# Row-sum accumulation of two short attention blocks per unit moved from the Scalar engine's activation to a Vector engine reduction

A Trainium2 kernel in raw Bass, reviewed for correctness before it was run.

## The reference

~~~python
import numpy as np
import jax
import jax.numpy as jnp
def _softmax(x, axis=-1):
    return jax.nn.softmax(x, axis=axis)
def _gelu(x):
    return jax.nn.gelu(x, approximate=True)
def _silu(x):
    return jax.nn.silu(x)
def _sigmoid(x):
    return jax.nn.sigmoid(x)
def _layernorm(x, axis=-1, eps=1e-05):
    m = jnp.mean(x, axis=axis, keepdims=True)
    v = jnp.var(x, axis=axis, keepdims=True)
    return (x - m) / jnp.sqrt(v + eps)
def _scatter_add(tgt, idx, src, axis=0):
    return tgt.at[idx].add(src)
def _segment_sum(src, seg, n):
    return jax.ops.segment_sum(src, seg, n)
kernel_name = 'mk_seq_postln_d1_jaxref_r4_2a0948'
def setup_inputs(seed: int=0):
    np.random.seed(seed)
    _w = jnp.asarray
    def _L0_attn_setup():
        import jax, jax.numpy as jnp
        import numpy as np
        N_EMBD = 256
        N_HEAD = 16
        HEAD_DIM = N_EMBD // N_HEAD
        ROPE_BASE = 10000.0
        def _apply_rotary(x, cos, sin):
            x1, x2 = (x[..., 0::2], x[..., 1::2])
            return jnp.concatenate([x1 * cos - x2 * sin, x1 * sin + x2 * cos], axis=-1)
        key = jax.random.key(seed)
        k1, k2, k3, k4 = jax.random.split(key, 4)
        B, T, C = (4, 256, N_EMBD)
        x = jax.random.normal(k1, (B, T, C), dtype=jnp.float32)
        Wqkv = jax.random.normal(k2, (C, 3 * C), dtype=jnp.float32) * (1.0 / np.sqrt(C))
        Wproj = jax.random.normal(k3, (C, C), dtype=jnp.float32) * (1.0 / np.sqrt(C))
        cascade_w = jnp.ones((N_HEAD - 1,), dtype=jnp.float32) * 0.1
        return {'x': x, 'Wqkv': Wqkv, 'Wproj': Wproj, 'cascade_w': cascade_w}
    _L0_attn_in = _L0_attn_setup()
    def _L0_ffn_setup():
        import jax, jax.numpy as jnp
        import numpy as np
        B, S, H, I, E = (2, 1024, 256, 128, 8)
        key = jax.random.key(seed)
        ks = jax.random.split(key, 5)
        scale_h = 1.0 / np.sqrt(H)
        scale_i = 1.0 / np.sqrt(I)
        return {'hidden_states': jax.random.normal(ks[0], (B, S, H), dtype=jnp.float32), 'gate_w': jax.random.normal(ks[1], (E, H), dtype=jnp.float32) * scale_h, 'w_gate': jax.random.normal(ks[2], (E, I, H), dtype=jnp.float32) * scale_h, 'w_up': jax.random.normal(ks[3], (E, I, H), dtype=jnp.float32) * scale_h, 'w_down': jax.random.normal(ks[4], (E, H, I), dtype=jnp.float32) * scale_i}
    _L0_ffn_in = _L0_ffn_setup()
    _d = {'L0_attn_x': _L0_attn_in['x'], 'L0_attn_Wqkv': _L0_attn_in['Wqkv'], 'L0_attn_Wproj': _L0_attn_in['Wproj'], 'L0_attn_cascade_w': _L0_attn_in['cascade_w'], 'L0_ffn_gate_w': _L0_ffn_in['gate_w'], 'L0_ffn_w_gate': _L0_ffn_in['w_gate'], 'L0_ffn_w_up': _L0_ffn_in['w_up'], 'L0_ffn_w_down': _L0_ffn_in['w_down']}
    _x0 = _d['L0_attn_x']
    _d['L0_attn_x'] = jax.random.normal(jax.random.fold_in(jax.random.key(seed), 1), (16, 1024, 256), dtype=_x0.dtype)
    del _x0
    return _d
def reference(L0_attn_x, L0_attn_Wqkv, L0_attn_Wproj, L0_attn_cascade_w, L0_ffn_gate_w, L0_ffn_w_gate, L0_ffn_w_up, L0_ffn_w_down):
    def _L0_attn_ref(x, Wqkv, Wproj, cascade_w):
        import jax, jax.numpy as jnp
        import numpy as np
        N_EMBD = 256
        N_HEAD = 16
        HEAD_DIM = N_EMBD // N_HEAD
        ROPE_BASE = 10000.0
        def _apply_rotary(x, cos, sin):
            x1, x2 = (x[..., 0::2], x[..., 1::2])
            return jnp.concatenate([x1 * cos - x2 * sin, x1 * sin + x2 * cos], axis=-1)
        B, T, C = x.shape
        H, hd = (N_HEAD, HEAD_DIM)
        qkv = x @ Wqkv
        q, k, v = jnp.split(qkv, 3, axis=-1)
        q = q.reshape(B, T, H, hd).transpose(0, 2, 1, 3)
        k = k.reshape(B, T, H, hd).transpose(0, 2, 1, 3)
        v = v.reshape(B, T, H, hd).transpose(0, 2, 1, 3)
        inv_freq = 1.0 / ROPE_BASE ** (jnp.arange(0, hd, 2, dtype=jnp.float32) / hd)
        t = jnp.arange(T, dtype=jnp.float32)
        causal = jnp.triu(jnp.ones((T, T), dtype=bool), k=1)
        scale = 1.0 / np.sqrt(hd)
        head_outputs = []
        cascade_bias = None
        for i in range(H):
            freq_scale = ROPE_BASE ** (i / H)
            freqs = jnp.outer(t, inv_freq * freq_scale)
            cos, sin = (jnp.cos(freqs), jnp.sin(freqs))
            q_rot = _apply_rotary(q[:, i], cos, sin)
            k_rot = _apply_rotary(k[:, i], cos, sin)
            att = jnp.einsum('btd,bsd->bts', q_rot, k_rot) * scale
            if cascade_bias is not None:
                att = att + cascade_w[i - 1] * cascade_bias
            att = jnp.where(causal, -jnp.inf, att)
            att = jax.nn.softmax(att, axis=-1)
            out_i = jnp.einsum('bts,bsd->btd', att, v[:, i])
            head_outputs.append(out_i)
            cascade_bias = jnp.mean(att, axis=1, keepdims=True)
        out = jnp.concatenate(head_outputs, axis=-1)
        return out @ Wproj
    def _L0_ffn_ref(hidden_states, gate_w, w_gate, w_up, w_down):
        import jax, jax.numpy as jnp
        import numpy as np
        B, S, H, I, E = (2, 1024, 256, 128, 8)
        b, s, h = hidden_states.shape
        x = hidden_states.reshape(-1, h)
        logits = x @ gate_w.T
        top_v = jnp.max(logits, axis=-1)
        sel = jnp.argmax(logits, axis=-1)
        rw = jax.nn.sigmoid(top_v)
        out = jnp.zeros_like(x)
        n_exp = gate_w.shape[0]
        for e in range(n_exp):
            mask = (sel == e).astype(x.dtype)
            xs = x * (rw * mask)[:, None]
            g = xs @ w_gate[e].T
            u = xs @ w_up[e].T
            out = out + u * jax.nn.silu(g) @ w_down[e].T
        return out.reshape(b, s, h)
    x = L0_attn_x
    x = _layernorm(x + _L0_attn_ref(x, L0_attn_Wqkv, L0_attn_Wproj, L0_attn_cascade_w), axis=-1)
    x = _layernorm(x + _L0_ffn_ref(x, L0_ffn_gate_w, L0_ffn_w_gate, L0_ffn_w_up, L0_ffn_w_down), axis=-1)
    return x
_drawn_inputs = setup_inputs
def setup_inputs(seed=0):
    import zlib
    import numpy as np
    out = dict(_drawn_inputs(seed))
    spreads = {'L0_attn_cascade_w': (0.10000000149011612, 0.2)}
    factors = {}
    for name, (base, spread) in spreads.items():
        noise = np.random.default_rng([zlib.crc32(name.encode()), seed]).standard_normal(out[name].shape)
        drawn = base * np.exp(spread * noise) if base else spread * noise
        out[name] = jnp.asarray(drawn.astype(out[name].dtype))
    for name, factor in factors.items():
        out[name] = (out[name] * factor).astype(out[name].dtype)
    return out
~~~

## The kernel before

This version passed the check below.

Parts that the change does not touch are left out, as marked.

~~~python
import numpy as np
import concourse.bass as bass
from concourse import mybir
F32 = mybir.dt.float32
BF16 = mybir.dt.bfloat16
I32 = mybir.dt.int32
ALU = mybir.AluOpType
EXP = mybir.ActivationFunctionType.Exp
TANH = mybir.ActivationFunctionType.Tanh
COPY = mybir.ActivationFunctionType.Copy
IDENTITY = mybir.ActivationFunctionType.Identity
AX = mybir.AxisListType
P = 128
MASKED = -1e30
BIG = 3e38
class Line:
    def __init__(self, engine):
        self.e, self.passed = engine, {}
    def wait_ge(self, sem, value):
        if value > self.passed.get(id(sem), 0):
            self.passed[id(sem)] = value
            self.e.wait_ge(sem, value)
# ... lines 23 to 29 left out
def block_kernel(nc, x, xt, wqkv, wproj, cascade, gate, experts, ident_d, identb_d, mask_d, window_d, prefix_d,
                 cos_d, sin_d, tile_no_d, expert_no_d, row_no_d, block_no_d, iota_d, zeros_d, out):
    from contextlib import ExitStack
    B, T, C = xt.shape[0], xt.shape[2], xt.shape[1]
    NH = 16
    HD = C // NH
    TB = T // P
    KT = C // P
    HPT = P // HD
    SLOTS = 4
    GROUPS = B // SLOTS
    UNITS = B * NH
    BLOCKS = UNITS * TB
    SPAN = HPT * SLOTS
    ROUNDS = GROUPS * KT
    NPART = 3
    PRODUCTS = 6
    ROWS_QK = PRODUCTS * HD
    ROWS_A = ROWS_QK + NPART
    NSHIFT = NPART + 2
    ROWS_B = ROWS_A + NSHIFT
    TURNED = (NPART + NSHIFT) * TB
    Q_PARTS = (0, 0, 0, 1, 1, 2)
    K_PARTS = (0, 1, 2, 0, 1, 0)
    SCALE = HD ** -0.5
    E = experts.shape[0] // P
    I = P
    WROW = experts.shape[1]
    GTOK = SLOTS * T
    GBLK = GTOK // P
    TILES = GBLK + E - 1
    NTOK = B * T
    ROW = C + 1
    EPS = 1e-5
    LN2 = 0.6931471805599453
    WB = 512
    STRIP = 32
    TURN_AT = 3
    QUADS = SLOTS * TB // 4
    BATCH = 2
    NET = 4
    NPARTS = 3
    NEG = 4
    TWO_ONES = float(np.array([0x3f803f80], np.uint32).view(np.float32)[0])
    SWAP = [i ^ 1 for i in range(32)]
# ... lines 75 to 84 left out
    A_ORDER = [0, 7, 1, 6, 2, 5, 3, 4]
    B_ORDER = [0, 7, 1, 6, 2, 5, 3, 4]
    A_LONG = [(i + 1) * P for i in A_ORDER]
    B_LONG = [(TB - j) * P for j in B_ORDER]
# ... lines 89 to 95 left out
    LAST_FIN = (0, 1, 0, 1, 4, 2, 3, 5)
    FIN = {g: 2 if g < GROUPS - 1 else 6 for g in range(GROUPS)}
    def finisher_no(g, q):
        return q % 2 if g < GROUPS - 1 else LAST_FIN[q]
    RUN = {g: 4 if g < GROUPS - 1 else 8 for g in range(GROUPS)}
# ... lines 101 to 111 left out
    GPSIMD = (0, 3)
    LAG = 5
# ... lines 114 to 141 left out
    ROUTE_OPS = 14
    HOT = 4
# ... lines 144 to 174 left out
    PE_KINDS = {"qk_a", "qk_b", "v_a", "v_b", "f_pa", "f_pb", "f_t", "f_gate", "f_turn", "r_count", "r_sum", "t_turn", "t_gu",
                "t_down"}
    PE_PLACES = (1,2,0,1,0,1,1,2)
# ... lines 178 to 319 left out
    TILE_OF = {(g, j): (j % RUN[g], j // RUN[g]) for g in range(GROUPS) for j in range(TILES)}
    ctx = ExitStack()
    with ctx:
        def sb(name, shape, dt=F32):
            return ctx.enter_context(nc.sbuf_tensor(name, shape, dt))
        def pb(name, shape, dt=F32):
            return ctx.enter_context(nc.psum_tensor(name, shape, dt))
        def signal(name):
            return ctx.enter_context(nc.semaphore(name))
        qk_parts = nc.dram_tensor("qk_parts", [2, NPART, C, B, T], BF16).ap()
        head_out = nc.dram_tensor("head_out", [GROUPS, TB // 2, NH, HD, SLOTS, 2 * P], F32).ap()
        x2_rows = [nc.dram_tensor(f"x2_rows{g}", [GTOK, ROW], F32).ap() for g in range(GROUPS)]
# ... lines 332 to 347 left out
        A_RING, B_RING = ring_places(A_LONG, NEG), ring_places(B_LONG, NET)
# ... lines 349 to 389 left out
        NORM_COLS = 6 + 2 + 3 + 1
        FINISHER_COLS = KT * WB + 4 * ROW + 4 * NORM_COLS + 4 * (2 * E + 2)
        RUNNER_COLS = 2 * ROW + 2 * C + 2 * P + WROW + BATCH * (C + NORM_COLS)
# ... lines 393 to 421 left out
        finishers += [Finisher(name, stack[:, :, :, :].rearrange("p a b c -> p (a b c)").bitcast(F32))
                      for name, stack in (("q", q_stack), ("k", k_stack))]
        finishers += [Finisher("fa", att_a[:, 0:FINISHER_COLS]), Finisher("ft", att_t[:, 0:FINISHER_COLS])]
        runners = [Runner(f"r{i}") for i in range(4)]
        runners += [Runner(f"v{i}", v_cols[:, i * RUNNER_COLS:(i + 1) * RUNNER_COLS]) for i in range(3)]
        runners.append(Runner("a", att_a[:, 0:RUNNER_COLS]))
        FIN_OF, fin_jobs = {}, {f: [] for f in range(6)}
        for g in range(GROUPS):
            for q in range(QUADS):
                f = finisher_no(g, q)
                fin_jobs[f].append(g * QUADS + q)
                FIN_OF[g * QUADS + q] = (f, len(fin_jobs[f]))
        run_jobs = {r: [] for r in range(8)}
        for g in range(GROUPS):
            for j in range(TILES):
                run_jobs[j % RUN[g]].append((g, j))
        RUN_NO = {n: k for r in run_jobs for k, n in enumerate(run_jobs[r])}
        XS, xs_used = {}, {}
        gathers = {}
        for r in run_jobs:
            for n in run_jobs[r]:
                b = TILE_OF[n][1] % 2
                xs_used.setdefault((r, b), []).append(n)
                gathers[n] = len(xs_used[r, b])
                XS[n] = (b, xs_used[r, b][-2] if gathers[n] > 1 else None)
        BATCH_OF, batch_lists = {}, {}
        for g in range(GROUPS):
            for r in range(RUN[g]):
                tiles = list(range(r, TILES, RUN[g]))
                for m in range(0, len(tiles), BATCH):
                    b = (g, tuple(tiles[m:m + BATCH]))
                    batch_lists.setdefault(r, []).append(b)
                    for j in b[1]:
                        BATCH_OF[g, j] = (b, batch_lists[r][-2] if len(batch_lists[r]) > 1 else None)
        def runner_of(n):
            return runners[TILE_OF[n][0]]
# ... lines 458 to 468 left out
        in_tile = sb("in_tile", [P, GBLK])
        of_tile = sb("of_tile", [P, GBLK])
        row_hot = sb("row_hot", [P, 2, HOT, P], BF16)
        tile_hot = sb("tile_hot", [P, GBLK, 2, TILES], BF16)
        at_least = sb("at_least", [P, TILES, E])
        tile_e = sb("tile_e", [P, TILES])
        weight_id = sb("weight_id", [P, TILES], I32)
        found = sb("found", [P, 2, TILES])
        number = sb("number", [P, 2, TILES])
        out_id = sb("out_id", [P, TILES], I32)
        in_id = sb("in_id", [P, TILES], I32)
        of_token = sb("of_token", [P, 3, TILES], I32)
        scores = pb("scores", [P, 5 * WB])
        pv = pb("pv", [P, 2 * P])
        side = pb("side", [P, 2, WB])
        def bank_ap(b):
            return side[:, b, :] if b < 2 else scores[:, (b - 2) * WB:(b - 1) * WB]
        s_loaded, s_w_qkv = signal("s_loaded"), signal("s_w_qkv")
        s_set_up = signal("s_set_up")
        s_a_filled, s_b_filled = signal("s_a_filled"), signal("s_b_filled")
        s_max = signal("s_max")
        s_exp_a, s_exp_b = signal("s_exp_a"), signal("s_exp_b")
        s_pv = signal("s_pv")
        s_guess, s_eguess = signal("s_guess"), signal("s_eguess")
        s_shifted, s_biased = signal("s_shifted"), signal("s_biased")
        s_small = signal("s_small")
        s_oev = signal("s_oev")
        s_hout = [signal(f"s_hout{i}") for i in range(2)]
        s_last = [signal(f"s_last{i}") for i in range(SLOTS)]
        s_stack = [signal(f"s_stack{i}") for i in range(2)]
        s_first = [signal(f"s_first{i}") for i in range(SLOTS)]
        s_shift = [signal(f"s_shift{i}") for i in range(SLOTS)]
        s_bias = [[signal(f"s_bias{i}_{j}") for j in range(SLOTS)] for i in range(2)]
        s_rows, s_rows_out = signal("s_rows"), signal("s_rows_out")
        s_parts = [signal(f"s_parts{i}") for i in range(NPARTS)]
        s_tables = signal("s_tables")
        s_xt = [signal(f"s_xt{i}") for i in range(2)]
        s_dve, s_pool = signal("s_dve"), signal("s_pool")
        KINDS = ("qk_b", "qk_turn", "qk_sin", "qk_first", "qk_less", "qk_second", "qk_third", "v_b", "v_move",
                 "f_pb", "f_add", "f_aggr", "f_root", "f_newton", "f_norm", "f_t", "f_tm", "f_gate", "f_across", "f_turn", "f_logit", "f_cand",
                 "f_chance", "f_hot", "f_weigh",
                 "r_count", "r_copy", "r_weights", "r_hot", "r_sum", "r_take", "r_ids",
                 "t_scale", "t_turn", "t_turned", "t_gu", "t_tanh", "t_up",
                 "t_down", "t_add", "t_aggr", "t_root", "t_newton", "t_norm")
        s = {kind: signal(f"s_{kind}") for kind in KINDS}
        ALL_LOADED = 16 * 13
        READY = 6
        CASCADE = 7
        DONE_PV = BLOCKS
        def wait_bank(pe, before):
            if before is None:
                return
            kind, key = before
            if kind == "rows":
                pe.wait_ge(s_rows_out, key)
            elif kind == "attention":
                pe.wait_ge(s_exp_b, BLOCKS)
                pe.wait_ge(s_max, BLOCKS)
            else:
                pe.wait_ge(s[kind], nth[kind, key])
        def where(stage, p):
            width = (A_LONG if stage == "a" else B_LONG)[p]
            if stage == "a":
                base = (4 if p % 2 == 0 else 0) * WB
            else:
                base = (2 if p % 2 == 0 else 4) * WB
            return base, base + width
        FILL_ORDER = [[("a", 0), ("a", 1), ("b", 1), ("b", 2)], [("a", 2), ("a", 3)], [("b", 3), ("b", 4)], [("a", 4), ("a", 5)],
                      [("b", 5), ("b", 6)], [("a", 6), ("a", 7)], [("b", 7)], [("next", 0)]]
        TAKE_ORDER = [[0, 1], [2, 3], [], [4, 5], [], [6, 7], [], []]
        VALUE_ORDER = {0: [(3, 6)], 1: [(3, 7)], 2: [(2, 0)], 3: [(2, 1)], 4: [(2, 2), (2, 3)], 5: [], 6: [(2, 4), (2, 5)], 7: []}
        def tensor_program(engine):
            pe = Line(engine)
            def fill_a(x_, p):
                u = x_
                _, h, slot = coords(u)
                hh = head(u)
                qs, ks = q_stack[:, h % 2, slot, :], k_stack[:, h % 2, slot, :]
                base, end = where("a", p)
                i = A_ORDER[p]
                if p == 0:
                    if u == 0:
                        pe.wait_ge(s["qk_turn"], 16)
                        pe.wait_ge(s["v_move"], 8)
                        pe.wait_ge(s_loaded, ALL_LOADED)
                        pe.wait_ge(s_set_up, READY)
                    if hh == 0:
                        pe.wait_ge(s_first[slot], 192)
                    else:
                        pe.wait_ge(s_stack[h % 2], 192 * (hh // 2 + h % 2))
                    pe.wait_ge(s_bias[h % 2][slot], 16 * (hh // 2 + 1))
                pe.wait_ge(s_max, blocks_done(u, p - 2))
                if p % 2 == 0:
# ... lines 562 to 584 left out
            def att_v(u, p):
                k, j = u * TB + p, B_ORDER[p]
                group, h, slot = coords(u)
                r = group * KT + h // HPT
                par, col, ring = r % 2, (h % HPT) * HD, p % NET
                pe.wait_ge(s_exp_b, k + 1)
                if p == 0:
                    pe.wait_ge(s["v_move"], nth["v_move", 2 * (r * SLOTS + slot) + 1])
                    pe.wait_ge(s_oev, u)
                w = att_t[:, B_RING[ring]:B_RING[ring] + B_LONG[p]].rearrange("p (n c) -> p n c", c=P)
                lhsT = v_sb[:, par, slot, j * P + col:j * P + col + 2 * HD]
                for c in range(P // STRIP):
# ... lines 597 to 600 left out
            for st in steps:
                x_, i = st.x, st.i
                if x_ is not None:
                    for n, (which, block) in enumerate(FILL_ORDER[i]):
                        if which == "a" and x_ < UNITS:
                            fill_a(x_, block)
                        if which == "b" and 0 <= x_ - 2 < UNITS:
# ... lines 608 to 720 left out
                                made = engine.matmul(room[:, two * P:(two + 1) * P], r.w_gu[:, k, two, :],
                                                     r.xwT[:, k * P:(k + 1) * P], start=(k == 0), stop=(k == KT - 1))
                        made.then_inc(s["t_gu"], 1)
                    elif kind == "t_down":
                        r = runner_of(n)
                        pe.wait_ge(s["t_up"], nth["t_up", n])
                        wait_bank(pe, stage.before)
                        engine.matmul(room[:, 0:C], r.hiddenT, r.w_down, start=True, stop=True).then_inc(s["t_down"], 1)
        def load_x(line, engine, n):
            r, slot = divmod(n, SLOTS)
            k, was = x_room(n)[0], x_before(n)
            if was >= 0:
                line.wait_ge(s["v_b"], nth["v_b", 2 * was + 1])
                line.wait_ge(s["qk_b"], nth["qk_b", 4 * was + 3])
            engine.dma_start(xT[k], xt[r // KT * SLOTS + slot].rearrange("(k p) t -> p k t", p=P)).then_inc(s_xt[k], 16)
        def scalar_program(engine):
            act = Line(engine)
            def exp_a(u, p):
                n, ring, i = u % 2, A_RING[p % NEG], A_ORDER[p]
                taken = att_a[:, ring:ring + A_LONG[p]]
                act.wait_ge(s_max, blocks_done(u, p))
                engine.activation(taken, taken, EXP, scale=-1.0, bias=neg_max[:, n, i:i + 1],
                                  accum_out=row_sum[:, n, i:i + 1]).then_inc(s_exp_a, 1)
            def exp_b(u, p):
                n, ring, k, j = u % 2, B_RING[p % NET], u * TB + p, B_ORDER[p]
                base, end = where("b", p)
                if p == 0 and u >= 2:
                    act.wait_ge(s_biased, biased_count(u - 2))
                if u == 0:
                    act.wait_ge(s["qk_sin"], 4 * SLOTS)
                act.wait_ge(s_pv, k - NET + 1)
                act.wait_ge(s_b_filled, k + 1)
                engine.activation(att_t[:, ring:ring + end - base], scores[:, base:end], EXP,
                                  accum_out=col_sum[:, n, j:j + 1]).then_inc(s_exp_b, 1)
            for t, st in enumerate(steps):
                x_, i = st.x, st.i
                if x_ is not None:
                    for which in ("b", "a"):
                        if which == "a" and x_ < UNITS:
                            exp_a(x_, i)
                        if which == "b" and 0 <= x_ - 2 < UNITS:
                            exp_b(x_ - 2, i)
                    if i == 0 and 0 <= x_ - 1 < UNITS:
                        act.wait_ge(s_guess, x_)
                        act.wait_ge(s_shifted, x_ - 1)
                        engine.activation(egl[:, :], guess[:, :], EXP, scale=-1.0).then_inc(s_eguess, 1)
                for stage in st.stages:
                    kind, n = stage.kind, stage.key
                    room = bank_ap(stage.bank) if stage.bank is not None else None
                    if kind == "qk_first" and t < PROLOGUE:
                        act.wait_ge(s["qk_sin"], nth["qk_sin", n])
                        act.wait_ge(s_parts[n % NPARTS], 16 * (n // NPARTS))
                        engine.activation(parts[:, n % NPARTS, 0, :], rotated[:, n % 2, :], COPY,
                                          scale=SCALE if n // 2 % 2 == 0 else 1.0).then_inc(s["qk_first"], 1)
                    elif kind == "qk_second" and t < PROLOGUE:
                        act.wait_ge(s["qk_less"], nth["qk_less", n])
# ... lines 777 to 786 left out
                    elif kind == "f_chance":
                        f = finishers[FIN_OF[n][0]]
                        act.wait_ge(s["f_cand"], nth["f_cand", n])
                        engine.activation(f.top[:, :], f.top[:, :], EXP, scale=-1.0).then_inc(s["f_chance"], 1)
                    elif kind == "f_tm" and t >= TAIL:
                        q, k = n
# ... lines 793 to 796 left out
                    elif kind == "f_norm" and t >= TAIL:
                        f = finishers[FIN_OF[n][0]]
                        act.wait_ge(s["f_newton"], nth["f_newton", n])
                        for j in range(4):
                            made = engine.activation(f.x2[:, j, 0:C], f.x2[:, j, 0:C], IDENTITY, bias=f.norm.newton[:, 0, j:j + 1],
                                                     scale=f.norm.rstd[:, j:j + 1])
                        made.then_inc(s["f_norm"], 1)
                    elif kind == "t_norm" and t >= TAIL:
                        r = runner_of((n[0], n[1][0]))
                        act.wait_ge(s["t_newton"], nth["t_newton", n])
                        for k in range(len(n[1])):
                            made = engine.activation(r.y[:, k, :], r.y[:, k, :], IDENTITY, bias=r.norm.newton[:, 0, k:k + 1],
                                                     scale=r.norm.rstd[:, k:k + 1])
                        made.then_inc(s["t_norm"], 1)
                    elif kind == "t_turned" and t >= TAIL:
# ... lines 812 to 816 left out
                    elif kind == "t_scale" and t >= TAIL:
                        r, (b, _), was = runner_of(n), XS[n], earlier(n)
                        act.wait_ge(r.xs_sig[b], 16 * gathers[n])
                        if was:
                            act.wait_ge(s["t_turn"], nth["t_turn", was])
                        engine.activation(r.xw, r.xs[b][:, 0:C], COPY, scale=r.xs[b][:, C:ROW]).then_inc(s["t_scale"], 1)
                    elif kind == "t_tanh":
                        r, was = runner_of(n), earlier(n)
                        act.wait_ge(s["t_gu"], nth["t_gu", n])
                        if was:
                            act.wait_ge(s["t_up"], nth["t_up", was])
                        engine.activation(r.half, room[:, 0:P], TANH, scale=0.5).then_inc(s["t_tanh"], 1)
        def vector_program(engine):
            dve = Line(engine)
# ... lines 831 to 835 left out
            def half(norm, sem):
                dve.wait_ge(s_dve, own[0])
                engine.tensor_scalar(norm.newton[:, 1, :], norm.moments[:, :, 1], EPS, None, ALU.add)
                engine.tensor_scalar(norm.newton[:, 2, :], norm.moments[:, :, 1], EPS, -0.5, ALU.add, ALU.mult).then_inc(sem, 1)
            def newton_step(norm, sem, shift):
                a_, y_, h_ = (norm.newton[:, k, :] for k in range(3))
# ... lines 842 to 844 left out
                dve.wait_ge(s_dve, ev)
                made = engine.scalar_tensor_tensor(out=norm.rstd, in0=a_, scalar=1.5, in1=y_, op0=ALU.add, op1=ALU.mult)
                if shift:
                    dve.wait_ge(s_dve, chained(made))
                    made = engine.scalar_tensor_tensor(out=a_, in0=norm.moments[:, :, 0], scalar=-1.0, in1=norm.rstd, op0=ALU.mult,
                                                       op1=ALU.mult)
                made.then_inc(sem, 1)
            engine.memset(bits[:, :], 0.0).then_inc(s_set_up, 1)
            engine.memset(minus_half[:, :], -0.5).then_inc(s_set_up, 1)
            engine.memset(zerof[:, :], 0.0).then_inc(s_set_up, 1)
            engine.memset(v_sb[:, :, :, TB * P:], 0.0).then_inc(s_set_up, 1)
            for stack in (q_stack, k_stack):
                rows = stack[ROWS_QK:ROWS_B, :, :, :].rearrange("r a b t -> r (a b t)").bitcast(F32)
                engine.memset(rows, TWO_ONES).then_inc(s_set_up, 1)
            def row_max(u, p):
                n, ring, i = u % 2, A_RING[p % NEG], A_ORDER[p]
                base, end = where("a", p)
                if p == 0:
                    dve.wait_ge(s_shifted, u - 1)
                dve.wait_ge(s_a_filled, u * TB + p + 1)
                dve.wait_ge(s_exp_a, u * TB + p + 1 - NEG)
                if u == 0 and p == 0:
                    dve.wait_ge(s["qk_b"], nth["qk_b", 4 * SLOTS - 1])
                    dve.wait_ge(s["v_b"], nth["v_b", 2 * SLOTS - 1])
                engine.tensor_tensor_reduce(
                    out=att_a[:, ring:ring + end - base], in0=scores[:, base:end], in1=window[:, T - (end - base):T],
                    op0=ALU.add, op1=ALU.min, scale=-1.0, scalar=BIG, accum_out=neg_max[:, n, i:i + 1]).then_inc(s_max, 1)
            def copy_rows(x_, stage):
                dve.wait_ge(s_rows, x_)
                for was in (x_ - 3,):
                    if 0 <= was < UNITS:
                        dve.wait_ge(s_shift[was % SLOTS], 16 * (head(was) + 1))
                was = x_ - 5
                if 0 <= was < UNITS and coords(was)[1] < NH - 1:
                    hh = head(was) + 1
                    dve.wait_ge(s_bias[hh % 2][was % SLOTS], 16 * (hh // 2 + 1))
                engine.tensor_copy(rowsT[:, x_ % 2, :], bank_ap(stage.bank)[0:TURNED, 0:P // 2].bitcast(BF16)).then_inc(
                    s_rows_out, 1)
            for t, st in enumerate(steps):
                x_, i = st.x, st.i
                if t == PROLOGUE:
                    dve.wait_ge(s_loaded, ALL_LOADED)
                    engine.tensor_scalar(w_cas[:, :], w_cas[:, :], 1.0 / T, None, ALU.mult).then_inc(s_set_up, 1)
                if x_ is not None:
                    for n, block in enumerate(TAKE_ORDER[i]):
                        if x_ < UNITS:
                            row_max(x_, block)
                        for stage in st.stages:
                            if stage.kind == "rows" and n == 0:
                                copy_rows(x_, stage)
                    u = x_ - 3
                    if i == 1 and 0 <= u < UNITS:
                        _, h, slot = coords(u)
                        dve.wait_ge(s_pv, (u + 1) * TB)
                        dve.wait_ge(s_hout[h % 2], 64 * (head(u) // 2))
                        engine.tensor_copy(o_sb[:, h % 2, slot, :], pv[:, 0:2 * P]).then_inc(s_oev, 1)
                for stage in st.stages:
                    kind, n = stage.kind, stage.key
                    room = bank_ap(stage.bank) if stage.bank is not None else None
                    if kind == "qk_turn":
                        cols = slice(n % 2 * WB, (n % 2 + 1) * WB)
                        dve.wait_ge(s["qk_b"], nth["qk_b", n])
                        dve.wait_ge(s_tables, 32 * (n // 16 + 1))
                        was = n - 2 if n < 4 * SLOTS else n - 1
                        if was >= 0:
                            dve.wait_ge(s["qk_sin"], nth["qk_sin", was])
                        straight, crossed = turn_buf(n)
                        engine.tensor_tensor(straight, room, cosine[:, cols], ALU.mult)
                        engine.stream_shuffle(crossed, room, SWAP).then_inc(s["qk_turn"], 1)
                    elif kind == "qk_less":
                        b = n % 2
                        dve.wait_ge(s["qk_first"], nth["qk_first", n])
# ... lines 917 to 929 left out
                    elif kind == "f_add":
# ... lines 931 to 933 left out
                        dve.wait_ge(s["f_pb"], nth["f_pb", n])
                        engine.tensor_tensor(y_, room.rearrange("p (n c) -> p n c", n=2), y_, ALU.add).then_inc(s["f_add"], 1)
                        dve.wait_ge(s["f_add"], nth["f_add", n])
                        for j in range(2):
                            chained(engine.bn_stats(f.norm.stats[:, 2 * two + j, :], f.x2[:, 2 * two + j, 0:C]))
                    elif kind in ("f_aggr", "t_aggr"):
                        if kind == "f_aggr":
                            norm, of = finishers[FIN_OF[n][0]].norm, range(4)
                        else:
                            norm, of = runner_of((n[0], n[1][0])).norm, range(len(n[1]))
                        dve.wait_ge(s_dve, own[0])
                        for j in of:
# ... lines 946 to 1013 left out
                    elif kind == "r_op":
# ... lines 1015 to 1055 left out
                        elif k == 12:
                            chained(engine.tensor_copy(of_tile[:, :], place_i[:, :]))
                            if g:
                                for r in range(RUN[g - 1]):
                                    dve.wait_ge(runners[r].w_sig, 16 * len([j for j in run_jobs[r] if j[0] < g]))
                            chained(engine.tensor_scalar(tile_e[:, :], tile_e[:, :], float(E - 1), float(P), ALU.min,
                                                         ALU.mult))
                        else:
# ... lines 1064 to 1066 left out
                            engine.tensor_scalar(weight_id[:, :], tile_e[:, :], row_no[:, 0:1], None,
                                                 ALU.add).then_inc(s["r_weights"], 1)
                    elif kind == "r_tile":
                        g, k = n
# ... lines 1071 to 1097 left out
                    elif kind == "r_ids":
                        dve.wait_ge(s["r_take"], nth["r_take", n])
                        if n:
                            for r in range(RUN[n - 1]):
                                dve.wait_ge(runners[r].out_sig, 16 * len([k for k in run_jobs[r] if k[0] < n]))
                            dve.wait_ge(s["t_add"], TILES * n)
                        ev = chained(engine.scalar_tensor_tensor(
# ... lines 1105 to 1122 left out
                        dve.wait_ge(s_dve, ev)
                        engine.tensor_tensor(out_id[:, :], of_token[:, 0, :], number[:, 0, :], ALU.add).then_inc(s["r_ids"], 1)
                    elif kind == "t_turned" and t < TAIL:
                        was = earlier(n)
# ... lines 1127 to 1136 left out
                    elif kind == "t_gate":
                        r = runner_of(n)
                        dve.wait_ge(s["t_tanh"], nth["t_tanh", n])
                        chained(engine.scalar_tensor_tensor(out=r.half, in0=r.half, scalar=1.0, in1=room[:, 0:P], op0=ALU.add,
                                                            op1=ALU.mult))
                    elif kind == "t_up":
# ... lines 1143 to 1148 left out
                    elif kind == "t_add":
# ... lines 1150 to 1152 left out
                        if was:
                            last = (was[0], was[1][-1])
                            dve.wait_ge(r.out_sig, 16 * (RUN_NO[last] + 1))
                        engine.tensor_tensor(r.y[:, q, :], room[:, 0:C], r.xs[b][:, 0:C], ALU.add).then_inc(s["t_add"], 1)
                    elif kind == "t_stat":
                        r, q = runner_of(n), TILE_OF[n][1] % BATCH
                        dve.wait_ge(s["t_add"], nth["t_add", n])
                        chained(engine.bn_stats(r.norm.stats[:, q, :], r.y[:, q, :]))
                    elif kind == "t_norm" and t < TAIL:
                        r = runner_of((n[0], n[1][0]))
                        dve.wait_ge(s["t_newton"], nth["t_newton", n])
                        for k in range(len(n[1])):
                            made = engine.tensor_scalar(r.y[:, k, :], r.y[:, k, :], r.norm.moments[:, k, 0:1],
                                                        r.norm.rstd[:, k:k + 1], ALU.subtract, ALU.mult)
                        made.then_inc(s["t_norm"], 1)
        def pool_program(engine):
            pool = Line(engine)
            own = [0]
            def small(made):
                made.then_inc(s_small, 1)
                own[0] += 1
                return own[0]
            def part(first, i):
                return bits[:, first + i * TB:first + (i + 1) * TB]
            def two_parts(value, first, k):
                left = rest[:, k, :]
                yield small(engine.tensor_copy(part(first, 0), value))
                yield small(engine.tensor_tensor(left, value, part(first, 0), ALU.subtract))
                yield small(engine.tensor_copy(part(first, 1), left))
            for t, st in enumerate(steps):
                x_, i = st.x, st.i
                if x_ is not None and i == 0:
                    u = x_ - 1
                    if 0 <= u < UNITS:
                        n = u % 2
                        pool.wait_ge(s_exp_a, blocks_done(u, TB - 1))
                        pool.wait_ge(s_eguess, u)
                        engine.tensor_scalar(guess[:, :], row_sum[:, n, :].bitcast(I32), LN2 / 2 ** 23,
                                             0.0298 - 127 * LN2, ALU.mult, ALU.add).then_inc(s_guess, 1)
                    w = x_ - 3
                    biased = 0 <= w < UNITS and coords(w)[1] < NH - 1
                    shifted = 0 <= u < UNITS
                    ev_b = ev_s = 0
                    pool.wait_ge(s_rows, x_ - 1)
                    if shifted:
                        n = u % 2
                        pool.wait_ge(s_guess, u + 1)
                        ev_s = small(engine.tensor_tensor(shiftv[:, :], neg_max[:, n, :], guess[:, :], ALU.subtract))
                    if biased:
                        h = coords(w)[1]
                        pool.wait_ge(s_exp_b, blocks_done(w, TB - 1))
                        pool.wait_ge(s_set_up, CASCADE)
                        ev_b = small(engine.tensor_scalar(biasv[:, :], col_sum[:, w % 2, :], w_cas[:, h:h + 1], None, ALU.mult))
                    shift_at, bias_at = NPART * TB, 0
                    of_shift = two_parts(shiftv[:, :], shift_at, 0) if shifted else iter(())
                    of_bias = two_parts(biasv[:, :], bias_at, 1) if biased else iter(())
                    for _ in range(3):
# ... lines 1210 to 1221 left out
                    if shifted:
                        pool.wait_ge(s_eguess, u + 1)
                        ev = small(engine.tensor_tensor(ratio[:, :], row_sum[:, n, :], egl[:, :], ALU.mult))
                        pool.wait_ge(s_small, ev)
                        small(engine.tensor_scalar(poly[:, 0, :], ratio[:, :], -5 / 3, None, ALU.add))
                        ev = small(engine.tensor_scalar(d_[:, :], ratio[:, :], -1.0, None, ALU.add))
                        pool.wait_ge(s_small, ev - 1)
                        ev_p = small(engine.tensor_tensor(poly[:, 1, :], poly[:, 0, :], poly[:, 0, :], ALU.mult))
                        pool.wait_ge(s_small, ev)
                        ev = small(engine.tensor_tensor(square[:, :], d_[:, :], d_[:, :], ALU.mult))
                        pool.wait_ge(s_small, ev_p)
                        ev = small(engine.tensor_scalar(poly[:, 0, :], poly[:, 1, :], 1 / 4, 7 / 18, ALU.mult, ALU.add))
                        pool.wait_ge(s_small, ev)
                        ev = small(engine.tensor_tensor(square[:, :], square[:, :], poly[:, 0, :], ALU.mult))
# ... lines 1236 to 1242 left out
                for stage in st.stages:
                    kind, n = stage.kind, stage.key
                    if kind == "qk_sin":
# ... lines 1246 to 1253 left out
                        pool.wait_ge(s_small, ev)
                        engine.tensor_tensor(rotated[:, b, :], crossed, straight, ALU.add).then_inc(s["qk_sin"], 1)
                    elif kind == "qk_first" and t >= PROLOGUE:
                        pool.wait_ge(s["qk_sin"], nth["qk_sin", n])
# ... lines 1258 to 1274 left out
                    elif kind == "t_gather":
# ... lines 1276 to 1278 left out
                        if TILE_OF[n][0] == 7:
                            pool.wait_ge(s_exp_a, BLOCKS)
                        for f in range(FIN[g]):
                            jobs = len([q for q in fin_jobs[f] if q < (g + 1) * QUADS])
# ... lines 1283 to 1299 left out
        def sync_program(engine):
# ... lines 1301 to 1318 left out
            def load_stack(hh, n):
# ... lines 1320 to 1324 left out
                for b in range(NPARTS):
                    sp.wait_ge(s_parts[b], 16 * len(range(b, 16 * (group * KT + half + 1), NPARTS)))
                batches = slice(group * SLOTS, (group + 1) * SLOTS)
                if n < 2 * PRODUCTS:
# ... lines 1329 to 1336 left out
            def load_first_stack(slot):
                for b in range(NPARTS):
                    sp.wait_ge(s_parts[b], 16 * len(range(b, 4 * (slot + 1), NPARTS)))
                for n in range(2 * PRODUCTS):
                    qk, k = divmod(n, PRODUCTS)
# ... lines 1342 to 1344 left out
            for t, st in enumerate(steps):
# ... lines 1346 to 1368 left out
                for stage in st.stages:
# ... lines 1370 to 1404 left out
                    elif kind == "f_load":
# ... lines 1406 to 1418 left out
                        elif fi == 4:
                            sp.wait_ge(s_exp_a, BLOCKS)
                        elif fi == 5:
                            sp.wait_ge(s_pv, DONE_PV)
# ... lines 1423 to 1429 left out
                    elif kind == "t_weights":
# ... lines 1431 to 1435 left out
                        if TILE_OF[n][0] == 7:
                            sp.wait_ge(s_exp_a, BLOCKS)
                        if was:
                            sp.wait_ge(s["t_down"], nth["t_down", was])
# ... lines 1440 to 1449 left out
            for k in range(NPARTS):
                sp.wait_ge(s_parts[k], 16 * len(range(k, 16 * ROUNDS, NPARTS)))
            for slot in range(SLOTS):
                sp.wait_ge(s_last[slot], 64)
            for k, f in enumerate(finishers):
                sp.wait_ge(f.out_sig, 16 * len(fin_jobs[k]))
            for k, r in enumerate(runners):
                sp.wait_ge(r.out_sig, 16 * len(run_jobs[k]))
        with nc.Block() as block:
            block.tensor(tensor_program)
# ... lines 1460 to 1463 left out
def kernel(L0_attn_x, L0_attn_Wqkv, L0_attn_Wproj, L0_attn_cascade_w, L0_ffn_gate_w, L0_ffn_w_gate,
# ... lines 1465 to 1470 left out
    args = [nc.dram_tensor(f"in_{n}", a.shape, mybir.dt.from_np(a.dtype), kind="ExternalInput").ap()
            for n, a in arrays.items()]
    out = nc.dram_tensor("out_0", out_shape, F32, kind="ExternalOutput").ap()
# ... lines 1474 to 1476 left out
def lay_out(x, wqkv, wproj, cascade, gate, w_gate, w_up, w_down):
    x, wqkv, wproj, cascade, gate, w_gate, w_up, w_down = (
        np.ascontiguousarray(a) for a in (x, wqkv, wproj, cascade, gate, w_gate, w_up, w_down))
    B, T, C = x.shape
    E, I, _ = w_gate.shape
    NH, SLOTS = cascade.shape[0] + 1, 4
    HD = C // NH
    GBLK = SLOTS * T // P
    TILES = GBLK + E - 1
# ... lines 1486 to 1517 left out
~~~

## The change

The exponentials of the query-major blocks leave their row sums through `accum_out` on the Scalar engine. This version lightens that engine: for block positions 0 and 2 of each unit, the activation writes only the exponentials. The Vector engine then adds them from the `att_a` ring with `tensor_reduce`, at steps 2 and 4, before the ring places are taken again. A new semaphore, `s_sum_a`, tells the Pool engine when both sums of a unit are in `row_sum`.

~~~diff
--- before.py
+++ after.py
@@ -486,8 +486,9 @@
         s_loaded, s_w_qkv = signal("s_loaded"), signal("s_w_qkv")
         s_set_up = signal("s_set_up")
         s_a_filled, s_b_filled = signal("s_a_filled"), signal("s_b_filled")
         s_max = signal("s_max")
+        s_sum_a = signal("s_sum_a")
         s_exp_a, s_exp_b = signal("s_exp_a"), signal("s_exp_b")
         s_pv = signal("s_pv")
         s_guess, s_eguess = signal("s_guess"), signal("s_eguess")
         s_shifted, s_biased = signal("s_shifted"), signal("s_biased")
@@ -536,8 +537,9 @@
         FILL_ORDER = [[("a", 0), ("a", 1), ("b", 1), ("b", 2)], [("a", 2), ("a", 3)], [("b", 3), ("b", 4)], [("a", 4), ("a", 5)],
                       [("b", 5), ("b", 6)], [("a", 6), ("a", 7)], [("b", 7)], [("next", 0)]]
         TAKE_ORDER = [[0, 1], [2, 3], [], [4, 5], [], [6, 7], [], []]
         VALUE_ORDER = {0: [(3, 6)], 1: [(3, 7)], 2: [(2, 0)], 3: [(2, 1)], 4: [(2, 2), (2, 3)], 5: [], 6: [(2, 4), (2, 5)], 7: []}
+        A_SUMS = {2: 0, 4: 2}
         def tensor_program(engine):
             pe = Line(engine)
             def fill_a(x_, p):
                 u = x_
@@ -738,10 +740,13 @@
             def exp_a(u, p):
                 n, ring, i = u % 2, A_RING[p % NEG], A_ORDER[p]
                 taken = att_a[:, ring:ring + A_LONG[p]]
                 act.wait_ge(s_max, blocks_done(u, p))
-                engine.activation(taken, taken, EXP, scale=-1.0, bias=neg_max[:, n, i:i + 1],
-                                  accum_out=row_sum[:, n, i:i + 1]).then_inc(s_exp_a, 1)
+                if p in A_SUMS.values():
+                    engine.activation(taken, taken, EXP, scale=-1.0, bias=neg_max[:, n, i:i + 1]).then_inc(s_exp_a, 1)
+                else:
+                    engine.activation(taken, taken, EXP, scale=-1.0, bias=neg_max[:, n, i:i + 1],
+                                      accum_out=row_sum[:, n, i:i + 1]).then_inc(s_exp_a, 1)
             def exp_b(u, p):
                 n, ring, k, j = u % 2, B_RING[p % NET], u * TB + p, B_ORDER[p]
                 base, end = where("b", p)
                 if p == 0 and u >= 2:
@@ -868,8 +873,13 @@
                     dve.wait_ge(s["v_b"], nth["v_b", 2 * SLOTS - 1])
                 engine.tensor_tensor_reduce(
                     out=att_a[:, ring:ring + end - base], in0=scores[:, base:end], in1=window[:, T - (end - base):T],
                     op0=ALU.add, op1=ALU.min, scale=-1.0, scalar=BIG, accum_out=neg_max[:, n, i:i + 1]).then_inc(s_max, 1)
+            def sum_a(u, p):
+                ring, i = A_RING[p % NEG], A_ORDER[p]
+                dve.wait_ge(s_exp_a, u * TB + p + 1)
+                engine.tensor_reduce(row_sum[:, u % 2, i:i + 1], att_a[:, ring:ring + A_LONG[p]], AX.X, ALU.add).then_inc(
+                    s_sum_a, 1)
             def copy_rows(x_, stage):
                 dve.wait_ge(s_rows, x_)
                 for was in (x_ - 3,):
                     if 0 <= was < UNITS:
@@ -891,8 +901,10 @@
                             row_max(x_, block)
                         for stage in st.stages:
                             if stage.kind == "rows" and n == 0:
                                 copy_rows(x_, stage)
+                    if i in A_SUMS and x_ < UNITS:
+                        sum_a(x_, A_SUMS[i])
                     u = x_ - 3
                     if i == 1 and 0 <= u < UNITS:
                         _, h, slot = coords(u)
                         dve.wait_ge(s_pv, (u + 1) * TB)
@@ -1184,8 +1196,9 @@
                 if x_ is not None and i == 0:
                     u = x_ - 1
                     if 0 <= u < UNITS:
                         n = u % 2
+                        pool.wait_ge(s_sum_a, len(A_SUMS) * (u + 1))
                         pool.wait_ge(s_exp_a, blocks_done(u, TB - 1))
                         pool.wait_ge(s_eguess, u)
                         engine.tensor_scalar(guess[:, :], row_sum[:, n, :].bitcast(I32), LN2 / 2 ** 23,
                                              0.0298 - 127 * LN2, ALU.mult, ALU.add).then_inc(s_guess, 1)
~~~

## The check

The check is the build for the chip, then a run in the instruction-level simulator with its race detector on. The run must end, and the outputs must be finite and agree with the reference within bounds. The ways it can end:

A. it passes
B. a data race: two accesses to the same memory (SBUF, PSUM or DRAM) that nothing orders, a PSUM bank conflict among them
C. a semaphore race: a wait that different increments can meet, or an increment or clear that is not ordered with a wait and can change what the wait sees
D. deadlock or hang: instructions wait on each other for ever, whether the build finds the cycle, the simulator stops, or the run times out
E. NaN or inf turns up in an output or on the way
F. wrong values: finite, but they differ from the reference by more than the check allows
G. a read of memory that was never written or still holds another tile's data, or an access out of bounds
H. the build refuses the kernel: no space, an operand or instruction that the hardware rules do not allow, or a check of the builder such as low-precision accumulation
I. the chip stops the program with an error

## The review, before the run

**Sizes.** `A_ORDER` gives positions 0 and 2 the block indices 0 and 1, of 128 and 256 columns. With `NEG = 4`, position 0 shares a ring place with position 4, and position 2 with position 6.

**att_a, Scalar write to Vector read.** `sum_a` waits `s_exp_a >= u * TB + p + 1`, which is the completion of exactly `exp_a(u, p)`. Only the Scalar engine increments `s_exp_a`, in order, so the threshold names one instruction. Safe.

**att_a, Vector read to next write.** The next writer of place 0 is `row_max(u, 4)`, issued at step 3 by `TAKE_ORDER`; `sum_a(u, 0)` is issued at step 2. The next writer of place 2 is `row_max(u, 6)` at step 5; `sum_a(u, 2)` is at step 4. Both pairs run on the Vector engine in program order.

No wait on `s_sum_a` stands between them. The fill of position 4 waits only on `row_max(u, 2)` and on `exp_b(u - 2, 3)`, so it does not imply that the sum has finished. The order is that of one in-order engine, an earlier read before a later write. The Trainium skill's Vector engine page measures stale data for a same-engine read after a write, which is the opposite direction. This place deserves the least trust, because it depends on the detector accepting in-order write-after-read.

The later in-place `exp_a(u, 4)` waits for `s_max` of `row_max(u, 4)`, so it also follows the sum.

**att_a in the tail.** Finisher `fa` and runner `a` reuse the buffer after `s_exp_a >= BLOCKS`. The last `exp_a` needs `row_max(255, 7)`, issued at step 5, after `sum_a(255, 2)` at step 4. In-order completion covers the reduction. The kernel already relies on this where `tensor_tensor(straight, ...)` is covered by the increment on the following `stream_shuffle`.

**row_sum, write to read.** Pool waits `len(A_SUMS) * (u + 1)`. Two increments per unit give 2(u+1) after unit u and 512 after 256 units. The `s_exp_a` wait for the other six columns stays. Columns 0 and 1 now have only the Vector engine as writer, and no column is left unwritten.

**row_sum, reuse two units later.** `row_max(u, 0)` waits `s_shifted >= u - 1`, so Pool has finished unit u-2. That includes the `ratio` read, since `egl` reuse depends on the same count. `sum_a(u, 0)` follows this wait on the same engine. Safe.

**Deadlock.**
- `sum_a(u, 0)` at Vector step 2 needs `exp_a(u, 0)`, at Scalar step 0. `row_max(u, 4)` already demanded it one step later.
- `sum_a(u, 2)` at step 4 needs `exp_a(u, 2)` at Scalar step 2, already demanded at step 5.
- In steady state, bank 4 alternates between a and b blocks. Filling a2 and a4 already requires the Scalar engine to be past exp_b 1 and 3, so both waits are met on arrival.
- For the first two units, which have no b blocks, the Scalar engine needs only earlier `row_max` results and, in unit 1, the `s_guess` of unit 0.
- Pool's wait for unit u stands at step 0 of unit u+1, after both sums in Vector order. The Scalar wait on `s_guess` gains no backward edge.

**Wait deduplication.** `Line` drops the later equal waits in `row_max(u, 4)` and `row_max(u, 6)`, correctly.

**Shapes and dtype.** The reduction goes from [P, 128] or [P, 256] to [P, 1]. `att_a` is handed to `Finisher` and `Runner` without the `bitcast(F32)` that the stacks need, so it is fp32, and so is `row_sum`. No low-precision output arises. The positional order `AX.X, ALU.add` cannot be checked from the visible lines, but `AX` was already defined before the change.

**Numerics.** The same exponentials are summed in fp32 over the same masked widths; only rounding order changes. Both branches keep `scale=-1.0` and the same bias.

**Semaphore budget.** One more is needed; the visible signals come to about 93 plus those of 14 finishers and runners, under the 256 on the core, of which some are reserved.

Chances: A 0.78, B 0.11, C 0.01, D 0.03, E 0.01, F 0.02, G 0.01, H 0.03, I 0.00.

Forecast: A

## The result

The version failed with a data race.

~~~text
RaceCondition: Single-core race (core 0)
WRITE(att_a) without proper synchronization with prior op READ(att_a) which is DVE instruction #80, but this WRITE is only synchronized with DVE instructions through #77.
Prior Instruction I-38873 : DVE TensorReduce wait:S[s_exp_a]>=1 out=[dt.float32@row_sum_set:[[16, 128], [1, 1]]] in=[dt.float32@att_a_set:[[2816, 128], [1, 128]]] op=AluOpType.add axis=AxisListType.X  update:S[s_sum_a]++1
Current Instruction I-38875 : DVE TENSOR_TENSOR_REDUCE_ADD_MIN wait:S[s_a_filled]>=5 out=[dt.float32@att_a_set:[[2816, 128], [1, 384]], dt.float32@neg_max_set+2:[[16, 128], [1, 1]]] in=[dt.float32@scores_set+2048:[[2560, 128], [1, 384]], dt.bfloat16@window_set+640:[[1024, 128], [1, 384]], 300000000000000000000000000000000000000, -1] isa_opcode=174 verify=True op_name=TENSOR_TENSOR_REDUCE_ADD_MIN rd1_en=True subdim=0 shape=CustomDveShape.TTSS imm2=0.0 row=1 perf_max=0 stateful=False 
~~~

## The repair

A later version passed the same check. Against the failing version:

~~~diff
--- before.py
+++ after.py
@@ -862,18 +862,21 @@
                 rows = stack[ROWS_QK:ROWS_B, :, :, :].rearrange("r a b t -> r (a b t)").bitcast(F32)
                 engine.memset(rows, TWO_ONES).then_inc(s_set_up, 1)
             def row_max(u, p):
                 n, ring, i = u % 2, A_RING[p % NEG], A_ORDER[p]
                 base, end = where("a", p)
                 if p == 0:
                     dve.wait_ge(s_shifted, u - 1)
                 dve.wait_ge(s_a_filled, u * TB + p + 1)
                 dve.wait_ge(s_exp_a, u * TB + p + 1 - NEG)
+                summed = len([b for b in A_SUMS.values() if b <= p - NEG])
+                if u or summed:
+                    dve.wait_ge(s_sum_a, max(u * len(A_SUMS) + summed, 1))
                 if u == 0 and p == 0:
                     dve.wait_ge(s["qk_b"], nth["qk_b", 4 * SLOTS - 1])
                     dve.wait_ge(s["v_b"], nth["v_b", 2 * SLOTS - 1])
                 engine.tensor_tensor_reduce(
                     out=att_a[:, ring:ring + end - base], in0=scores[:, base:end], in1=window[:, T - (end - base):T],
                     op0=ALU.add, op1=ALU.min, scale=-1.0, scalar=BIG, accum_out=neg_max[:, n, i:i + 1]).then_inc(s_max, 1)
             def sum_a(u, p):
                 ring, i = A_RING[p % NEG], A_ORDER[p]
                 dve.wait_ge(s_exp_a, u * TB + p + 1)
~~~

## Why

The change gives the `att_a` ring a second reader, but the ring's writer still waits only for the first one.

`sum_a` reads `att_a[:, ring:ring + A_LONG[p]]` and signals `s_sum_a`. Only the Pool engine waits on that semaphore, before it uses `row_sum`. The next writer of the same ring place is `row_max(u, p + 4)`, since `NEG = 4`, and it has no wait on `s_sum_a`.

**The pair in the message.** The prior instruction waits `s_exp_a` >= 1 and reads 128 columns. In `sum_a` the threshold is `u * TB + p + 1`, so this is `sum_a(0, 0)`. The current instruction waits `s_a_filled` >= 5 and writes 384 columns. That is `row_max(0, 4)`: 0 + 4 + 1 = 5, and `A_ORDER[4]` = 2 gives 3 * 128 = 384. Both start at the beginning of `att_a`, so the first 128 columns overlap.

**What orders the write.**
- Its wait `dve.wait_ge(s_exp_a, u * TB + p + 1 - NEG)` asks for 1. `sum_a` has already passed 1, so `Line` issues nothing. In any case it certifies `exp_a(0, 0)`, which precedes the reduction.
- Its wait on `s_a_filled` leads back through `pe.wait_ge(s_max, blocks_done(u, p - 2))` in `fill_a` to `row_max(0, 2)`. That instruction belongs to step 1, while `sum_a(0, 0)` belongs to step 2.

Both chains therefore end before the reduction. This fits the tool's statement that the write is synchronized with DVE only through #77 while the read is #80. For this pair, program order on the Vector engine did not count as an edge for the detector.

By the visible waits, `sum_a(u, 2)` and `row_max(u, 6)` have the same gap. The fill of position 6 needs `row_max(u, 4)` at step 3, and the sum stands at step 4. The tool stopped before any report on that pair.

**The repair.** The lines that matter are `summed = ...` and the wait on `s_sum_a` in `row_max`. With sums at positions 0 and 2, `summed` is 0 for positions 0 to 3, 1 for 4 and 5, and 2 for 6 and 7. So `row_max(u, 4)` waits for 2u + 1, which means `sum_a(u, 0)` is complete. `row_max(u, 6)` waits for 2u + 2, which means `sum_a(u, 2)` is complete.

Only the Vector engine increments `s_sum_a`, and each sum waited for stands earlier in its queue, so the wait can neither be met by a different increment nor deadlock.

This is a true completion edge between reader and writer, so it cures the missing order rather than hiding it. The repaired version passed the same check.

Some of the new expression does no work. At positions 0 to 3 of a later unit the value 2u was passed at position 6 of the unit before, so `Line` drops it. Positions 5 and 7 repeat 4 and 6. The `max(..., 1)` never changes the value, since the `if` already makes it at least 1.

The evidence does not settle which instruction is #77, because stages between the visible lines are left out. No run shows the wait at position 4 alone.

## On a chip

Nothing shown proves harm on a chip. The Trainium skill's page "VectorE: DVE Perf Modes" measures stale data for a same-engine read after a write, whereas here an earlier read is followed by a later write in a strict FIFO queue, a direction that page does not measure. If the write did overtake the read, a row sum would include the new block's negated scores in place of exponentials.

## The review in hindsight

The review found the exact pair and called it the place of least trust, then forecast A and gave B 0.11. It wrote "No wait on `s_sum_a` stands between them" and showed that the fill of position 4 does not imply that the sum has finished.

The step that went wrong is the next one: "The order is that of one in-order engine, an earlier read before a later write." It noted that this "depends on the detector accepting in-order write-after-read", and left that open. No quoted line shows the detector accepting such a pair without a semaphore.

The review cites the increment on `stream_shuffle` covering the preceding `tensor_tensor` for the tail, where the waiter does observe a later increment; nothing printed contradicts that use. `row_max(0, 4)` observes no increment at or after the reduction, so that precedent would not carry over to the ring.

The code gave a hint. The old ring protected its sole reader with `dve.wait_ge(s_exp_a, u * TB + p + 1 - NEG)` in `row_max`, and the change added a reader without a matching wait. The Vector program also waits on its own results, as in `dve.wait_ge(s["f_add"], nth["f_add", n])`. That case is read-after-write, but it shows a place where this kernel does not treat queue order alone as enough.

## What to carry to other kernels

When a change adds a compute instruction that reads a ring buffer, the next writer of that place needs a wait that certifies the new reader or, if both run on one engine, at least an explicit drain between them. Trace each semaphore chain of the writer back to the last instruction it certifies, and compare that with the reader's place in the queue. Here the detector reported an earlier read and a later write, both on the Vector engine, as a race when no semaphore joined them.
